# A change to a kernel

A Trainium2 kernel in Tile for eight cores. Each change is traced through the code before it is run; then its result is given, and at the end why.

## The inputs

From the reference program:

~~~python
kernel_name = 'mk_seq_preln_d1_jaxref_r8_a8cc95'
~~~

The reference program's inputs, by name, type and shape, before any split over the cores:

~~~text
L0_attn_x: bfloat16 [1, 2048, 256]
L0_attn_w_qkv: bfloat16 [384, 256]
L0_attn_w_proj: bfloat16 [256, 256]
L0_attn_q_gain: bfloat16 [16]
L0_ffn_w_router: bfloat16 [256, 8]
L0_ffn_w1: bfloat16 [8, 256, 176]
L0_ffn_w2: bfloat16 [8, 176, 256]
L0_ffn_w3: bfloat16 [8, 256, 176]
L0_ffn_ws1: bfloat16 [256, 352]
L0_ffn_ws2: bfloat16 [352, 256]
L0_ffn_ws3: bfloat16 [256, 352]
~~~

## The kernel

This version passes the check below. Lines that stand in the diff are not repeated here, as marked.

~~~python
import numpy as np
import ml_dtypes
import concourse.bass as bass
import concourse.tile as tile
from concourse import mybir
F32 = mybir.dt.float32
BF16 = mybir.dt.bfloat16
F16 = mybir.dt.float16
ACT = mybir.ActivationFunctionType
ALU = mybir.AluOpType
AX = mybir.AxisListType
T, D, H, KV, HD = 2048, 256, 16, 4, 16
E, F, FS = 8, 176, 352
HID = E * F + FS
NHT = 14
RMS_EPS = 1.1920929e-07
LN_EPS = 1e-5
SHIFT = 6.0
NEG = -30000.0
def input_shard_spec():
    return {}
def _rope():
    inv = (np.float32(1.0) / np.float32(10000.0) ** (np.arange(0, HD, 2, dtype=np.float32) / np.float32(HD))).astype(np.float32)
    fr = np.outer(np.arange(T, dtype=np.float32), inv).astype(np.float32)
    c, s = np.cos(fr).astype(np.float32), np.sin(fr).astype(np.float32)
    return np.concatenate([c, c, s, -s], axis=1)
def kernel(tc, ins, outs):
    nc = tc.nc
    out = outs[0]
    x = ins["L0_attn_x"][0]
    wqkv, wproj, gain = ins["L0_attn_w_qkv"], ins["L0_attn_w_proj"], ins["L0_attn_q_gain"]
    wr, w1, w2, w3 = ins["L0_ffn_w_router"], ins["L0_ffn_w1"], ins["L0_ffn_w2"], ins["L0_ffn_w3"]
    ws1, ws2, ws3 = ins["L0_ffn_ws1"], ins["L0_ffn_ws2"], ins["L0_ffn_ws3"]
    rope = _rope()
    ktab_np = np.ascontiguousarray(rope.reshape(16, 128, 32).transpose(1, 0, 2))
    qtab_np = np.ascontiguousarray(rope.reshape(2, 128, 8, 32).transpose(2, 1, 0, 3))
    ma = np.zeros((8, 128, 128), np.float16)
# ... lines 38 to 49 stand in the diff
    sel[8, E * F:HID] = 1.0
    ktab_d = nc.inline_tensor(ktab_np, name="ktab_c")
    qtab_d = nc.inline_tensor(qtab_np, name="qtab_c")
    ma_d = nc.inline_tensor(ma, name="ma_c")
# ... lines 54 to 62 stand in the diff
        pp = st.enter_context(tc.tile_pool(name="pp", bufs=4))
        ps_s = st.enter_context(tc.tile_pool(name="ps_s", bufs=3, space=bass.MemoryType.PSUM))
# ... lines 65 to 164 stand in the diff
            mv = wk.tile([128, n, 2], F32, name=f"mv{nm}", tag=f"mv{nm}")
            for t in range(n):
                nc.vector.bn_stats(out=bs[:, t, :], in_=src[:, t, :])
                nc.vector.bn_aggr(out=mv[:, t, :], in_=bs[:, t, :])
            return mv
        def mm_u(o, xTt, cols, n0, n1):
            for k in range(2):
                nc.tensor.matmul(out=o, lhsT=xTt[:, k, cols], rhs=WT[:, k, n0:n1], start=(k == 0), stop=False)
            for k in range(2):
                nc.tensor.matmul(out=o, lhsT=xTt[:, k, cols], rhs=MU[:, n0:n1], start=False, stop=(k == 1))
        def rope_into(eng, dst, kn, tab, n, hh, nm):
            a = wk.tile([128, n, hh, 16], F32, name=f"ra{nm}", tag=f"ra{nm}")
            b = wk.tile([128, n, hh, 16], F32, name=f"rb{nm}", tag=f"rb{nm}")
# ... lines 178 to 278 stand in the diff
            for t in range(2):
                pt = ps_m.tile([128, 2, 128], BF16, name="ptp", tag="m")
# ... lines 281 to 319 stand in the diff
            nc.vector.reciprocal(out=sg[:], in_=sg[:])
            cs = wk.tile([128, 1], F32, name="cs", tag="cs")
# ... lines 322 to 333 stand in the diff
                cp = pool.tile([128, 4, 128], F32, name="cp", tag=tg)
# ... lines 335 to 384 stand in the diff
            cc.remote_dma_broadcast_einops(every[:], o_sb[:], remote_sem=recv, repeat="R p b f -> S p b R f")
            cc.wait_inc(recv, 16, acquire=[every[:]])
        ov = out[0].rearrange("(b p c) d -> p b (c d)", b=2, p=128, c=8)
        nc.sync.dma_start(out=ov, in_=every.rearrange("p b c f -> p b (c f)"))
~~~

## The check

Each version is built for the chip and then run in the instruction-level simulator with its race detector on. The run must end, and the outputs must be finite and agree with the reference within bounds. A version can fail by a data race, a semaphore race, a deadlock, NaN or inf, wrong values, a read of memory that it has not written, or a refusal by the build. The simulator fills memory that was never written with NaN and refuses most reads of bytes that still belong to an earlier tile. Tile gives a tile its slot at its first write; tiles of one tag take their slots in the order in which the code first writes them, while other ready work may be reordered; a deadlock over slots is found when the kernel is built.

## Change 1, to the kernel above

~~~diff
--- before.py
+++ after.py
@@ -38,12 +38,10 @@
     mb = np.zeros((128, 4, 16), np.float16)
     kk = np.arange(128)
     for c in range(8):
-        for h in range(4):
-            for j in range(16):
-                ma[c, 32 * h + j] = np.where(kk > 8 * j + c, NEG, 0.0)
-    for h in range(4):
         for j in range(16):
-            mb[32 * h + j, :, j] = 1.0
+            ma[c, j] = np.where(kk > 8 * j + c, NEG, 0.0)
+    for j in range(16):
+        mb[j, :, j] = 1.0
     sel = np.zeros((9, NHT * 128), ml_dtypes.bfloat16)
     for e in range(E):
         sel[e, e * F:(e + 1) * F] = 1.0
@@ -54,9 +52,10 @@
     mb_d = nc.inline_tensor(mb, name="mb_c")
     sel_d = nc.inline_tensor(sel, name="sel_c")
     idh_d = nc.inline_tensor(np.eye(128, dtype=np.float16), name="idh_c")
+    idf_d = nc.inline_tensor(np.eye(128, dtype=np.float32), name="idf_c")
     idb_d = nc.inline_tensor(np.eye(128).astype(ml_dtypes.bfloat16), name="idb_c")
-    pid = nc.sync.partition_id()
     from contextlib import ExitStack
+    ET = mybir.EngineType
     with ExitStack() as st:
         cst = st.enter_context(tc.tile_pool(name="cst", bufs=1))
         wk = st.enter_context(tc.tile_pool(name="wk", bufs=2))
@@ -65,100 +64,112 @@
         ps_m = st.enter_context(tc.tile_pool(name="ps_m", bufs=1, space=bass.MemoryType.PSUM))
         ps_y = st.enter_context(tc.tile_pool(name="ps_y", bufs=1, space=bass.MemoryType.PSUM))
         w_sb = cst.tile([128, 3, 256], BF16, name="w_sb")
-        nc.sync.dma_start(out=w_sb[:], in_=wqkv.rearrange("(t p) d -> p t d", p=128))
         xT = [cst.tile([128, 2, 512], BF16, name=f"xT{c}") for c in range(4)]
         xt = [cst.tile([128, 4, 256], BF16, name=f"xt{c}") for c in range(4)]
         x_own = cst.tile([128, 2, 256], BF16, name="x_own")
         idh = cst.tile([128, 128], F16, name="idh")
         idb = cst.tile([128, 128], BF16, name="idb")
-        nc.scalar.dma_start(out=xt[0][:], in_=x[0:512, :].rearrange("(t p) d -> p t d", p=128))
-        nc.sync.dma_start_transpose(out=xT[0][:], in_=x[0:512, :])
-        nc.gpsimd.dma_start(out=idb[:], in_=idb_d[:, :])
-        nc.gpsimd.dma_start(out=idh[:], in_=idh_d[:, :])
+        idf = cst.tile([128, 128], F32, name="idf")
+        qtab = cst.tile([128, 2, 32], F32, name="qtab")
+        ktab = cst.tile([128, 16, 32], F32, name="ktab")
+        mas = cst.tile([128, 128], F16, name="mas")
+        mbs = cst.tile([128, 4, 16], F16, name="mbs")
+        gq = cst.tile([128, 16], BF16, name="gq")
+        wp_sb = cst.tile([128, 2, 256], BF16, name="wp_sb")
+        wr_sb = cst.tile([128, 2, 8], BF16, name="wr_sb")
+        sel_sb = cst.tile([9, NHT * 128], BF16, name="sel_sb")
+        w1_sb = cst.tile([128, 2, NHT * 128], BF16, name="w1_sb")
+        w3_sb = cst.tile([128, 2, NHT * 128], BF16, name="w3_sb")
+        w2_sb = cst.tile([128, NHT, 256], BF16, name="w2_sb")
+        wv = wqkv.rearrange("(t p) d -> p t d", p=128)
         xv = x.rearrange("(b p c) d -> c p b d", b=2, p=128, c=8)
-        nc.sync.dma_start(out=x_own[:], in_=xv[bass.ds(pid, 1)].rearrange("o p b d -> (o p) b d"))
-        qtab = cst.tile([128, 2, 32], F32, name="qtab")
-        nc.sync.dma_start(out=qtab[:], in_=qtab_d[bass.ds(pid, 1)].rearrange("o p b d -> (o p) b d"))
-        mas = cst.tile([128, 128], F16, name="mas")
-        nc.sync.dma_start(out=mas[:], in_=ma_d[bass.ds(pid, 1)].rearrange("o p k -> (o p) k"))
-        ktab = cst.tile([128, 16, 32], F32, name="ktab")
-        nc.scalar.dma_start(out=ktab[:], in_=ktab_d[:, :, :])
-        gq = cst.tile([128, 16], BF16, name="gq")
-        nc.scalar.dma_start(out=gq[:], in_=gain[:].partition_broadcast(128))
-        mbs = cst.tile([128, 4, 16], F16, name="mbs")
-        nc.scalar.dma_start(out=mbs[:], in_=mb_d[:, :, :])
-        for c in range(1, 4):
-            nc.sync.dma_start_transpose(out=xT[c][:], in_=x[512 * c:512 * (c + 1), :])
-            nc.scalar.dma_start(out=xt[c][:], in_=x[512 * c:512 * (c + 1), :].rearrange("(t p) d -> p t d", p=128))
-        wp_sb = cst.tile([128, 2, 256], BF16, name="wp_sb")
-        nc.gpsimd.dma_start(out=wp_sb[:], in_=wproj.rearrange("(t p) d -> p t d", p=128))
-        wr_sb = cst.tile([128, 2, 8], BF16, name="wr_sb")
-        nc.gpsimd.dma_start(out=wr_sb[:], in_=wr.rearrange("(k p) e -> p k e", p=128))
-        sel_sb = cst.tile([9, NHT * 128], BF16, name="sel_sb")
-        nc.gpsimd.dma_start(out=sel_sb[:], in_=sel_d[:, :])
-        w1_sb = cst.tile([128, 2, HID], BF16, name="w1_sb")
-        w3_sb = cst.tile([128, 2, HID], BF16, name="w3_sb")
-        w2_sb = cst.tile([128, NHT, 256], BF16, name="w2_sb")
-        for wsb, we, wsh in ((w1_sb, w1, ws1), (w3_sb, w3, ws3)):
-            for k in range(2):
-                nc.sync.dma_start(out=wsb[:, k, 0:E * F].rearrange("p (e f) -> p e f", e=E),
-                                  in_=we[:, 128 * k:128 * (k + 1), :].rearrange("e p f -> p e f"))
-            nc.sync.dma_start(out=wsb[:, :, E * F:], in_=wsh.rearrange("(k p) f -> p k f", p=128))
-        nc.sync.dma_start(out=w2_sb[:, 0:11, :], in_=w2[:, :, :].flatten_outer_dims().rearrange("(t p) d -> p t d", p=128))
-        nc.sync.dma_start(out=w2_sb[:, 11:13, :], in_=ws2[0:256, :].rearrange("(t p) d -> p t d", p=128))
-        nc.sync.dma_start(out=w2_sb[0:96, 13, :], in_=ws2[256:352, :])
+        with tc.manual_schedule(engines={ET.SP}):
+            nc.scalar.preload_act_table_set("natural_log_exp_and_others")
+            nc.sync.dma_start(out=w_sb[:, 2, :], in_=wv[:, 2, :])
+            nc.scalar.dma_start(out=idb[:], in_=idb_d[:, :])
+            nc.sync.dma_start_transpose(out=xT[0][:], in_=x[0:512, :])
+            nc.scalar.dma_start(out=xt[0][:], in_=x[0:512, :].rearrange("(t p) d -> p t d", p=128))
+            pid = nc.sync.partition_id()
+            nc.sync.dma_start(out=w_sb[:, 0:2, :], in_=wv[:, 0:2, :])
+            nc.sync.dma_start(out=x_own[:], in_=xv[bass.ds(pid, 1)].rearrange("o p b d -> (o p) b d"))
+            nc.scalar.dma_start(out=ktab[:], in_=ktab_d[:, :, :])
+            nc.scalar.dma_start(out=idh[:], in_=idh_d[:, :])
+            nc.sync.dma_start(out=qtab[:], in_=qtab_d[bass.ds(pid, 1)].rearrange("o p b d -> (o p) b d"))
+            nc.scalar.dma_start(out=gq[:], in_=gain[:].partition_broadcast(128))
+            nc.sync.dma_start(out=mas[:], in_=ma_d[bass.ds(pid, 1)].rearrange("o p k -> (o p) k"))
+            nc.sync.dma_start_transpose(out=xT[1][:], in_=x[512:1024, :])
+            nc.sync.dma_start(out=mbs[:], in_=mb_d[:, :, :])
+            nc.sync.dma_start(out=xt[1][:], in_=x[512:1024, :].rearrange("(t p) d -> p t d", p=128))
+            nc.sync.dma_start(out=wp_sb[:], in_=wproj.rearrange("(t p) d -> p t d", p=128))
+            for c in range(2, 4):
+                nc.sync.dma_start_transpose(out=xT[c][:], in_=x[512 * c:512 * (c + 1), :])
+                nc.sync.dma_start(out=xt[c][:], in_=x[512 * c:512 * (c + 1), :].rearrange("(t p) d -> p t d", p=128))
+            nc.sync.dma_start(out=wr_sb[:], in_=wr.rearrange("(k p) e -> p k e", p=128))
+            nc.sync.dma_start(out=idf[:], in_=idf_d[:, :])
+            nc.sync.dma_start(out=sel_sb[:], in_=sel_d[:, :])
+            for wsb, we, wsh in ((w1_sb, w1, ws1), (w3_sb, w3, ws3)):
+                for k in range(2):
+                    nc.sync.dma_start(out=wsb[:, k, 0:E * F].rearrange("p (e f) -> p e f", e=E),
+                                      in_=we[:, 128 * k:128 * (k + 1), :].rearrange("e p f -> p e f"))
+                nc.sync.dma_start(out=wsb[:, :, E * F:HID], in_=wsh.rearrange("(k p) f -> p k f", p=128))
+            nc.sync.dma_start(out=w2_sb[:, 0:11, :], in_=w2[:, :, :].flatten_outer_dims().rearrange("(t p) d -> p t d", p=128))
+            nc.sync.dma_start(out=w2_sb[:, 11:13, :], in_=ws2[0:256, :].rearrange("(t p) d -> p t d", p=128))
+            nc.sync.dma_start(out=w2_sb[0:96, 13, :], in_=ws2[256:352, :])
         ones = cst.tile([128, 128], BF16, name="ones")
-        nc.vector.memset(ones[:], 1.0)
         kpad = cst.tile([128, 16, 4, 32], F16, name="kpad")
         qpad = cst.tile([128, 2, 4, 4, 32], F16, name="qpad")
         vt = cst.tile([128, 16, 4, 17], F16, name="vt")
-        nc.gpsimd.memset(kpad[:], 0.0)
-        nc.gpsimd.memset(qpad[:], 0.0)
+        QTb = cst.tile([128, 2, 4, 4, 128], F16, name="QTb")
+        lneps = cst.tile([128, 1], F32, name="lneps")
+        nc.vector.memset(ones[:], 1.0)
+        nc.vector.memset(kpad[:], 0.0)
+        nc.vector.memset(kpad[:, :, :, 16:17], 1.0)
+        nc.vector.memset(QTb[:, 0], 0.0)
+        nc.gpsimd.memset(qpad[:, 0], 0.0)
         nc.gpsimd.memset(vt[:, :, :, 16:17], 1.0)
-        nc.gpsimd.memset(kpad[:, :, :, 16:17], 1.0)
+        nc.gpsimd.memset(lneps[:], LN_EPS)
         pdiag = [cst.tile([128, 16, 128], F16, name=f"pd{i}") for i in range(8)]
         for i in range(1, 8):
             nc.gpsimd.memset(pdiag[i][:, :, 0:16 * i], 0.0)
-        lneps = cst.tile([128, 1], F32, name="lneps")
-        nc.vector.memset(lneps[:], LN_EPS)
-        def rsqrt(o, i):
-            nc.scalar.activation(out=o, in_=i, func=ACT.Ln)
+        nc.gpsimd.memset(qpad[:, 1], 0.0)
+        nc.gpsimd.memset(QTb[:, 1], 0.0)
+        nc.gpsimd.memset(w1_sb[:, :, HID:], 0.0)
+        nc.gpsimd.memset(w3_sb[:, :, HID:], 0.0)
+        nc.gpsimd.memset(w2_sb[96:128, 13, :], 0.0)
+        def rsqrt(o, i, **kw):
+            nc.scalar.activation(out=o, in_=i, func=ACT.Ln, **kw)
             nc.scalar.activation(out=o, in_=o, func=ACT.Exp, scale=-0.5)
-        def ternary(src, nt, nm):
-            sb = cst.tile([128, nt * 2], BF16, name=f"{nm}_sb")
-            sf = cst.tile([128, nt * 2], F32, name=f"{nm}_sf")
-            thr = cst.tile([128, nt * 2], F32, name=f"{nm}_thr")
-            nthr = cst.tile([128, nt * 2], F32, name=f"{nm}_nthr")
+        def ternary(eng, src, n, nm):
+            sb = cst.tile([128, n * 2], BF16, name=f"{nm}_sb")
+            sf = cst.tile([128, n * 2], F32, name=f"{nm}_sf")
+            thr = cst.tile([128, n * 2], BF16, name=f"{nm}_thr")
+            nthr = cst.tile([128, n * 2], BF16, name=f"{nm}_nthr")
             sv = src.rearrange("p t (g k) -> p (t g) k", g=2)
             nc.vector.tensor_reduce(out=sf[:], in_=sv, axis=AX.X, op=ALU.add, apply_absolute_value=True)
             nc.vector.tensor_scalar(out=sb[:], in0=sf[:], scalar1=1.0 / 128, scalar2=1e-8, op0=ALU.mult, op1=ALU.max)
-            nc.vector.tensor_copy(out=sf[:], in_=sb[:])
-            nc.vector.tensor_scalar(out=thr[:], in0=sf[:], scalar1=257.0 / 512, scalar2=None, op0=ALU.mult)
-            nc.vector.tensor_scalar(out=nthr[:], in0=sf[:], scalar1=-257.0 / 512, scalar2=None, op0=ALU.mult)
-            a = cst.tile([128, nt, 256], BF16, name=f"{nm}_a")
-            b = cst.tile([128, nt, 256], BF16, name=f"{nm}_b")
-            wt = cst.tile([128, nt, 256], BF16, name=f"{nm}_wt")
-            av, bv = a.rearrange("p t (g k) -> p (t g) k", g=2), b.rearrange("p t (g k) -> p (t g) k", g=2)
-            for t in reversed(range(nt)):
-                for g in range(2):
-                    i = t * 2 + g
-                    nc.vector.tensor_scalar(out=av[:, i, :], in0=sv[:, i, :], scalar1=thr[:, i:i + 1], scalar2=sf[:, i:i + 1], op0=ALU.is_gt, op1=ALU.mult)
-                    nc.vector.tensor_scalar(out=bv[:, i, :], in0=sv[:, i, :], scalar1=nthr[:, i:i + 1], scalar2=sf[:, i:i + 1], op0=ALU.is_lt, op1=ALU.mult)
-                nc.vector.tensor_tensor(out=wt[:, t, :], in0=a[:, t, :], in1=b[:, t, :], op=ALU.subtract)
+            nc.vector.tensor_scalar(out=thr[:], in0=sb[:], scalar1=0.5, scalar2=None, op0=ALU.mult)
+            nc.vector.tensor_scalar(out=nthr[:], in0=sb[:], scalar1=-0.5, scalar2=None, op0=ALU.mult)
+            a = cst.tile([128, n * 2, 128], BF16, name=f"{nm}_a")
+            b = cst.tile([128, n * 2, 128], BF16, name=f"{nm}_b")
+            wt = cst.tile([128, n, 256], BF16, name=f"{nm}_wt")
+            bc = lambda s: s[:, :, None].to_broadcast([128, n * 2, 128])
+            nc.vector.tensor_tensor(out=a[:], in0=sv, in1=bc(thr), op=ALU.is_gt)
+            nc.vector.tensor_tensor(out=b[:], in0=sv, in1=bc(nthr), op=ALU.is_lt)
+            eng.tensor_tensor(out=a[:], in0=a[:], in1=b[:], op=ALU.subtract)
+            eng.tensor_tensor(out=wt.rearrange("p t (g k) -> p (t g) k", g=2), in0=a[:], in1=bc(sb), op=ALU.mult)
             return wt
-        wt = ternary(w_sb[:], 3, "tq")
         WT = cst.tile([128, 2, 384], BF16, name="WT")
         MU = cst.tile([128, 384], F16, name="MU")
-        def wT_rows(t):
-            pt = ps_s.tile([128, 2, 128], BF16, name="pt", tag="s")
-            for k in range(2):
-                nc.tensor.transpose(out=pt[:, k, :], in_=wt[:, t, 128 * k:128 * (k + 1)], identity=idb[:])
-            nc.vector.tensor_copy(out=WT[:, :, 128 * t:128 * (t + 1)], in_=pt[:])
-            pm = ps_s.tile([128, 128], F32, name="pm", tag="s")
-            for k in range(2):
-                nc.tensor.matmul(out=pm[:], lhsT=ones[:], rhs=WT[:, k, 128 * t:128 * (t + 1)], start=(k == 0), stop=(k == 1))
-            nc.scalar.mul(out=MU[:, 128 * t:128 * (t + 1)], in_=pm[:], mul=-1.0 / 256)
-        wT_rows(2)
+        def wT_rows(wt, t, n):
+            for s in range(n):
+                pt = ps_s.tile([128, 2, 128], BF16, name="pt", tag="s")
+                for k in range(2):
+                    nc.tensor.transpose(out=pt[:, k, :], in_=wt[:, s, 128 * k:128 * (k + 1)], identity=idb[:])
+                nc.scalar.copy(out=WT[:, :, 128 * (t + s):128 * (t + s + 1)], in_=pt[:])
+            pm = ps_s.tile([128, 128 * n], F32, name="pm", tag="s")
+            for k in range(2):
+                nc.tensor.matmul(out=pm[:], lhsT=ones[:], rhs=WT[:, k, 128 * t:128 * (t + n)], start=(k == 0), stop=(k == 1))
+            nc.scalar.mul(out=MU[:, 128 * t:128 * (t + n)], in_=pm[:], mul=-1.0 / 256)
         KT = cst.tile([128, 16, 128], F16, name="KT")
         def stats(src, n, nm):
             bs = wk.tile([128, n, 6], F32, name=f"bs{nm}", tag=f"bs{nm}")
@@ -178,101 +189,92 @@
             cc = tab[:, :, None, 0:16].to_broadcast([128, n, hh, 16])
             s1 = tab[:, :, None, 16:24].to_broadcast([128, n, hh, 8])
             s2 = tab[:, :, None, 24:32].to_broadcast([128, n, hh, 8])
-            eng.tensor_tensor(out=a[:], in0=kn[:], in1=cc, op=ALU.mult)
+            eng.tensor_tensor(out=a[:], in0=kn, in1=cc, op=ALU.mult)
             eng.tensor_tensor(out=b[:, :, :, 0:8], in0=kn[:, :, :, 8:16], in1=s1, op=ALU.mult)
             eng.tensor_tensor(out=b[:, :, :, 8:16], in0=kn[:, :, :, 0:8], in1=s2, op=ALU.mult)
             eng.tensor_tensor(out=dst, in0=a[:], in1=b[:], op=ALU.add)
-        def kv_chunk(c):
-            eng = nc.vector if c == 0 else nc.gpsimd
+        def kv_chunk(c, pool, tg, early):
+            kv = pool.tile([128, 4, 128], F32, name="kv", tag=tg)
+            for t in range(2):
+                mm_u(kv[:, t, :], xT[c], slice(128 * t, 128 * (t + 1)), 256, 384)
+            if not early:
+                yield
+            for t in range(2, 4):
+                mm_u(kv[:, t, :], xT[c], slice(128 * t, 128 * (t + 1)), 256, 384)
             mv = stats(xt[c], 4, "k")
-            kv = ps_m.tile([128, 4, 128], F32, name="kv", tag="m")
-            for t in range(4):
-                mm_u(kv[:, t, :], xT[c], slice(128 * t, 128 * (t + 1)), 256, 384)
+            ev = wk.tile([128, 4], F32, name="ev", tag="evk")
+            arg = wk.tile([128, 4, 5], F32, name="arg", tag="argk")
+            nc.vector.tensor_scalar(out=ev[:], in0=mv[:, :, 1], scalar1=LN_EPS, scalar2=RMS_EPS, op0=ALU.add, op1=ALU.mult)
+            nc.vector.tensor_scalar(out=arg[:, :, 4], in0=mv[:, :, 1], scalar1=LN_EPS, scalar2=1.0 / 256, op0=ALU.add, op1=ALU.mult)
+            yield
+            kv4 = kv[:, :, 0:64].rearrange("p t (h d) -> p t h d", h=4)
             sq = wk.tile([128, 4, 64], F32, name="sq", tag="sqk")
             nc.scalar.activation(out=sq[:], in_=kv[:, :, 0:64], func=ACT.Square)
             ss = wk.tile([128, 4, 4], F32, name="ss", tag="ssk")
             nc.vector.tensor_reduce(out=ss[:], in_=sq.rearrange("p t (h d) -> p t h d", h=4), axis=AX.X, op=ALU.add)
-            arg = wk.tile([128, 4, 5], F32, name="arg", tag="argk")
-            ev = wk.tile([128, 4], F32, name="ev", tag="evk")
-            nc.vector.tensor_scalar(out=ev[:], in0=mv[:, :, 1], scalar1=LN_EPS, scalar2=RMS_EPS, op0=ALU.add, op1=ALU.mult)
             nc.vector.scalar_tensor_tensor(out=arg[:, :, 0:4], in0=ss[:], scalar=1.0 / 16, in1=ev[:, :, None].to_broadcast([128, 4, 4]), op0=ALU.mult, op1=ALU.add)
-            nc.vector.tensor_scalar(out=arg[:, :, 4], in0=mv[:, :, 1], scalar1=LN_EPS, scalar2=1.0 / 256, op0=ALU.add, op1=ALU.mult)
+            yield
             rs = wk.tile([128, 4, 5], F32, name="rs", tag="rsk")
             rsqrt(rs[:], arg[:])
-            kn = wk.tile([128, 4, 4, 16], F32, name="kn", tag="kn")
-            nc.vector.tensor_tensor(out=kn[:], in0=kv[:, :, 0:64].rearrange("p t (h d) -> p t h d", h=4),
-                                    in1=rs[:, :, 0:4, None].to_broadcast([128, 4, 4, 16]), op=ALU.mult)
+            kb = rs[:, :, 0:4, None].to_broadcast([128, 4, 4, 16])
+            kdst = kpad[:, 4 * c:4 * c + 4, :, 0:16]
+            if early:
+                kr = wk.tile([128, 4, 4, 16], F32, name="kr", tag="kr")
+                rope_into(nc.vector, kr[:], kv4, ktab[:, 4 * c:4 * c + 4, :], 4, 4, "k")
+                nc.vector.tensor_tensor(out=kdst, in0=kr[:], in1=kb, op=ALU.mult)
+            else:
+                kn = wk.tile([128, 4, 4, 16], F32, name="kn", tag="kn")
+                nc.vector.tensor_tensor(out=kn[:], in0=kv4, in1=kb, op=ALU.mult)
+                rope_into(nc.gpsimd, kdst, kn[:], ktab[:, 4 * c:4 * c + 4, :], 4, 4, "k")
             nc.vector.tensor_tensor(out=vt[:, 4 * c:4 * c + 4, :, 0:16], in0=kv[:, :, 64:128].rearrange("p t (h d) -> p t h d", h=4),
                                     in1=rs[:, :, 4:5, None].to_broadcast([128, 4, 4, 16]), op=ALU.mult)
-            rope_into(eng, kpad[:, 4 * c:4 * c + 4, :, 0:16], kn, ktab[:, 4 * c:4 * c + 4, :], 4, 4, "k")
-            ktp = ps_m.tile([128, 4, 128], F16, name="ktp", tag="m")
+            yield
+            if not early:
+                yield
+                yield
+            ktp = pool.tile([128, 4, 128], F16, name="ktp", tag=tg)
             for t in range(4):
                 nc.tensor.transpose(out=ktp[:, t, :], in_=kpad[:, 4 * c + t, :, :].rearrange("p h d -> p (h d)"), identity=idh[:])
-            nc.vector.tensor_copy(out=KT[:, 4 * c:4 * c + 4, :], in_=ktp[:])
-        kv_chunk(0)
-        wT_rows(0)
-        wT_rows(1)
+            (nc.scalar.copy if early else nc.vector.tensor_copy)(out=KT[:, 4 * c:4 * c + 4, :], in_=ktp[:])
         g4 = cst.tile([128, 16], F32, name="g4")
-        nc.vector.tensor_scalar(out=g4[:], in0=gq[:], scalar1=0.25, scalar2=None, op0=ALU.mult)
-        gabs = cst.tile([128, 16], F32, name="gabs")
-        nc.scalar.activation(out=gabs[:], in_=gq[:], func=ACT.Abs)
-        for b in range(2):
-            nc.vector.tensor_scalar(out=qpad[:, b, :, :, 16].rearrange("p g h -> p h g"), in0=gabs.rearrange("p (h g) -> p h g", h=4),
-                                    scalar1=-4.0, scalar2=SHIFT, op0=ALU.mult, op1=ALU.add)
-        QT = cst.tile([128, 2, 4, 128], F16, name="QT")
+        gsh = cst.tile([128, 16], F32, name="gsh")
         xoT = cst.tile([128, 2, 256], BF16, name="xoT")
-        def q_block(b):
-            po = ps_s.tile([128, 2, 128], BF16, name="po", tag="s")
+        def q_block(b, pool, tg, early):
+            po = pool.tile([128, 2, 128], BF16, name="po", tag=tg)
             for k in range(2):
                 nc.tensor.transpose(out=po[:, k, :], in_=x_own[:, b, 128 * k:128 * (k + 1)], identity=idb[:])
-            nc.vector.tensor_copy(out=xoT[:, :, 128 * b:128 * (b + 1)], in_=po[:])
+            (nc.scalar.copy if early else nc.vector.tensor_copy)(out=xoT[:, :, 128 * b:128 * (b + 1)], in_=po[:])
             mv = stats(x_own[:, b:b + 1, :], 1, "q")
-            qp = ps_s.tile([128, 256], F32, name="qp", tag="s")
+            ev = wk.tile([128, 1], F32, name="evq", tag="evq")
+            nc.vector.tensor_scalar(out=ev[:], in0=mv[:, 0, 1:2], scalar1=LN_EPS, scalar2=RMS_EPS, op0=ALU.add, op1=ALU.mult)
+            nc.vector.tensor_copy(out=qpad[:, b, :, :, 16].rearrange("p g h -> p h g"), in_=gsh.rearrange("p (h g) -> p h g", h=4))
+            yield
+            qp = pool.tile([128, 256], F32, name="qp", tag=tg)
             mm_u(qp[:], xoT, slice(128 * b, 128 * (b + 1)), 0, 256)
+            yield
             sq = wk.tile([128, 256], F32, name="sqq", tag="sqq")
             nc.scalar.activation(out=sq[:], in_=qp[:], func=ACT.Square)
             ss = wk.tile([128, 16], F32, name="ssq", tag="ssq")
             nc.vector.tensor_reduce(out=ss[:], in_=sq.rearrange("p (h d) -> p h d", h=16), axis=AX.X, op=ALU.add)
-            ev = wk.tile([128, 1], F32, name="evq", tag="evq")
-            nc.vector.tensor_scalar(out=ev[:], in0=mv[:, 0, 1:2], scalar1=LN_EPS, scalar2=RMS_EPS, op0=ALU.add, op1=ALU.mult)
             nc.vector.tensor_scalar(out=ss[:], in0=ss[:], scalar1=1.0 / 16, scalar2=ev[:], op0=ALU.mult, op1=ALU.add)
+            yield
             rsqrt(ss[:], ss[:])
             nc.vector.tensor_tensor(out=ss[:], in0=ss[:], in1=g4[:], op=ALU.mult)
-            qn = wk.tile([128, 1, 16, 16], F32, name="qn", tag="qn")
-            nc.vector.tensor_tensor(out=qn[:, 0], in0=qp.rearrange("p (h d) -> p h d", h=16), in1=ss[:, :, None].to_broadcast([128, 16, 16]), op=ALU.mult)
-            qr = wk.tile([128, 1, 16, 16], F16, name="qr", tag="qr")
-            rope_into(nc.vector, qr[:], qn, qtab[:, b:b + 1, :], 1, 16, "q")
-            nc.vector.tensor_copy(out=qpad[:, b, :, :, 0:16].rearrange("p g h d -> p h g d"), in_=qr[:, 0].rearrange("p (h g) d -> p h g d", h=4))
-            qt = ps_s.tile([128, 4, 128], F16, name="qt", tag="s")
+            qr = wk.tile([128, 1, 16, 16], F32, name="qr", tag="qr")
+            rope_into(nc.vector, qr[:], qp[:, None, :].rearrange("p o (h d) -> p o h d", h=16), qtab[:, b:b + 1, :], 1, 16, "q")
+            nc.vector.tensor_tensor(out=qpad[:, b, :, :, 0:16].rearrange("p g h d -> p h g d"), in0=qr[:, 0].rearrange("p (h g) d -> p h g d", h=4),
+                                    in1=ss.rearrange("p (h g) -> p h g", h=4)[:, :, :, None].to_broadcast([128, 4, 4, 16]), op=ALU.mult)
+            yield
+            if not early:
+                yield
+            qt = pool.tile([128, 4, 128], F16, name="qt", tag=tg)
             for g in range(4):
                 nc.tensor.transpose(out=qt[:, g, :], in_=qpad[:, b, g, :, :].rearrange("p h d -> p (h d)"), identity=idh[:])
-            nc.vector.tensor_copy(out=QT[:, b], in_=qt[:])
-        q_block(0)
-        def attn_tile(b, t, yps, first, last):
-            i = t - 8 * b
-            diag = i >= 0
-            lo = 16 * i if diag else 0
-            pt = pdiag[i] if diag else pp.tile([128, 16, 128], F16, name="pt", tag="p")
-            for hp in range(2):
-                sp = ps_s.tile([128, 2, 4, 128], F32, name="sp", tag="s")
-                for h2 in range(2):
-                    h = 2 * hp + h2
-                    nc.tensor.matmul(out=sp[:, h2, :, lo:128], lhsT=KT[32 * h:32 * h + 17, t, :], rhs=QT[32 * h:32 * h + 17, b, :, lo:128],
-                                     start=True, stop=not diag, skip_group_check=True)
-                    if diag:
-                        nc.tensor.matmul(out=sp[:, h2, :, lo:lo + 16], lhsT=mas[32 * h:32 * h + 16, :], rhs=mbs[32 * h:32 * h + 16, :, :],
-                                         start=False, stop=True, skip_group_check=True)
-                nc.scalar.activation(out=pt[:, 8 * hp:8 * hp + 8, lo:128], in_=sp[:, :, :, lo:128].rearrange("p a g q -> p (a g) q"), func=ACT.Exp)
-            for hh in range(16):
-                nc.tensor.matmul(out=yps[:, hh, :], lhsT=pt[:, hh, :], rhs=vt[:, t, hh // 4, :], start=(first and hh == 0), stop=last, skip_group_check=True)
-        def attn_norm(b, yps):
-            rden = wk.tile([128, 16], F32, name="rden", tag="rden")
-            nc.vector.reciprocal(out=rden[:], in_=yps[:, :, 16])
-            yn = wk.tile([128, 16, 16], F16, name="yn", tag="yn")
-            nc.vector.tensor_tensor(out=yn[:], in0=yps[:, :, 0:16], in1=rden[:, :, None].to_broadcast([128, 16, 16]), op=ALU.mult)
-            return yn
+            for h in range(4):
+                eng = nc.scalar.copy if early and h % 2 else nc.vector.tensor_copy
+                eng(out=QTb[32 * h:32 * h + 32, b, h], in_=qt[32 * h:32 * h + 32])
         WpT = cst.tile([128, 2, 256], BF16, name="WpT")
-        wtp = ternary(wp_sb[:], 2, "tp")
+        wrc = cst.tile([128, 2, 8], F32, name="wrc")
         x1 = cst.tile([128, 2, 256], F32, name="x1")
         o_sb = cst.tile([128, 2, 256], BF16, name="o_sb")
         def wp_prep():
@@ -281,39 +283,92 @@
                 for k in range(2):
                     nc.tensor.transpose(out=pt[:, k, :], in_=wtp[:, t, 128 * k:128 * (k + 1)], identity=idb[:])
                 nc.vector.tensor_copy(out=WpT[:, :, 128 * t:128 * (t + 1)], in_=pt[:])
-        def post(b, yn, pool, tg):
+                yield
+            pw = ps_m.tile([128, 8], F32, name="pw", tag="m")
+            for k in range(2):
+                nc.tensor.matmul(out=pw[:], lhsT=ones[:], rhs=wr_sb[:, k, :], start=(k == 0), stop=(k == 1))
+            for k in range(2):
+                nc.vector.scalar_tensor_tensor(out=wrc[:, k, :], in0=pw[:], scalar=-1.0 / 256, in1=wr_sb[:, k, :], op0=ALU.mult, op1=ALU.add)
+            yield
+        yps = [None, None]
+        sps, pts = {}, {}
+        def scores(b, t, hp):
+            i = t - 8 * b
+            diag = i >= 0
+            lo = 16 * i if diag else 0
+            sp = ps_s.tile([128, 2, 4, 128], F32, name="sp", tag="s")
+            for h2 in range(2):
+                h = 2 * hp + h2
+                nc.tensor.matmul(out=sp[:, h2, :, lo:128], lhsT=KT[:, t, :], rhs=QTb[:, b, h, :, lo:128],
+                                 start=True, stop=not diag, skip_group_check=True)
+                if diag:
+                    nc.tensor.matmul(out=sp[:, h2, :, lo:lo + 16], lhsT=mas[:], rhs=mbs[:],
+                                     start=False, stop=True, skip_group_check=True)
+            sps[b, t, hp] = sp
+        def expo(b, t, hp):
+            i = t - 8 * b
+            lo = 16 * i if i >= 0 else 0
+            if hp == 0:
+                pts[b, t] = pdiag[i] if i >= 0 else pp.tile([128, 16, 128], F16, name="pt", tag="p")
+            sp = sps.pop((b, t, hp))
+            nc.scalar.activation(out=pts[b, t][:, 8 * hp:8 * hp + 8, lo:128], in_=sp[:, :, :, lo:128].rearrange("p a g q -> p (a g) q"), func=ACT.Exp)
+        def av(b, t, hp):
+            if t == 0 and hp == 0:
+                yps[b] = ps_y.tile([128, 16, 17], F32, name=f"y{b}", tag="y")
+            for hh in range(8 * hp, 8 * hp + 8):
+                nc.tensor.matmul(out=yps[b][:, hh, :], lhsT=pts[b, t][:, hh, :], rhs=vt[:, t, hh // 4, :],
+                                 start=(t == 0 and hh == 0), stop=(t == 8 * b + 7), skip_group_check=True)
+        def attn_norm(b):
+            rden = wk.tile([128, 16], F32, name="rden", tag="rden")
+            nc.vector.reciprocal(out=rden[:], in_=yps[b][:, :, 16])
+            yn = wk.tile([128, 16, 16], F16, name="yn", tag="yn")
+            nc.vector.tensor_tensor(out=yn[:], in0=yps[b][:, :, 0:16], in1=rden[:, :, None].to_broadcast([128, 16, 16]), op=ALU.mult)
+            return yn
+        def post(b, yn, pool, tg, tail):
             junk = wk.tile([128, 256], F32, name="junk", tag="junk")
             ssy = wk.tile([128, 1], F32, name="ssy", tag="ssy")
             nc.scalar.activation(out=junk[:], in_=yn.rearrange("p h d -> p (h d)"), func=ACT.Square, accum_out=ssy[:])
             nc.vector.tensor_scalar(out=ssy[:], in0=ssy[:], scalar1=1.0 / 256, scalar2=RMS_EPS * 256, op0=ALU.mult, op1=ALU.add)
-            rsqrt(ssy[:], ssy[:])
             yt = pool.tile([128, 2, 128], F16, name="ytp", tag=tg)
             for k in range(2):
                 nc.tensor.transpose(out=yt[:, k, :], in_=yn[:, 8 * k:8 * k + 8, :].rearrange("p h d -> p (h d)"), identity=idh[:])
             yT = wk.tile([128, 2, 128], F16, name="yT", tag="yT")
             nc.vector.tensor_copy(out=yT[:], in_=yt[:])
+            yield
+            rsqrt(ssy[:], ssy[:])
             pr = pool.tile([128, 256], F32, name="pr", tag=tg)
             for k in range(2):
                 nc.tensor.matmul(out=pr[:], lhsT=yT[:, k, :], rhs=WpT[:, k, :], start=(k == 0), stop=(k == 1))
             nc.vector.scalar_tensor_tensor(out=x1[:, b, :], in0=pr[:], scalar=ssy[:], in1=x_own[:, b, :], op0=ALU.mult, op1=ALU.add)
             mv = stats(x1[:, b:b + 1, :], 1, "l")
+            yield
+            yield
+            x1p = pool.tile([128, 2, 128], F32, name="x1p", tag=tg)
+            for k in range(2):
+                nc.tensor.transpose(out=x1p[:, k, :], in_=x1[:, b, 128 * k:128 * (k + 1)], identity=idf[:])
             r2 = wk.tile([128, 1], F32, name="r2", tag="r2")
-            nc.scalar.activation(out=r2[:], in_=mv[:, 0, 1:2], func=ACT.Ln, bias=lneps[:])
-            nc.scalar.activation(out=r2[:], in_=r2[:], func=ACT.Exp, scale=-0.5)
+            rsqrt(r2[:], mv[:, 0, 1:2], bias=lneps[:])
             hl = wk.tile([128, 256], F16, name="hl", tag="hl")
             nc.vector.tensor_scalar(out=hl[:], in0=x1[:, b, :], scalar1=mv[:, 0, 0:1], scalar2=r2[:], op0=ALU.subtract, op1=ALU.mult)
+            x1T = wk.tile([128, 2, 128], F32, name="x1T", tag="x1T")
+            (nc.scalar.copy if tail else nc.vector.tensor_copy)(out=x1T[:], in_=x1p[:])
+            nr2 = wk.tile([128, 1], F32, name="nr2", tag="nr2")
+            nc.vector.tensor_scalar(out=nr2[:], in0=r2[:], scalar1=-1.0, scalar2=None, op0=ALU.mult)
+            yield
             ht = pool.tile([128, 2, 128], F16, name="htp", tag=tg)
             for k in range(2):
                 nc.tensor.transpose(out=ht[:, k, :], in_=hl[:, 128 * k:128 * (k + 1)], identity=idh[:])
             hT = wk.tile([128, 2, 128], F16, name="hT", tag="hT")
             nc.vector.tensor_copy(out=hT[:], in_=ht[:])
+            yield
             lg = pool.tile([128, 8], F32, name="lg", tag=tg)
             for k in range(2):
-                nc.tensor.matmul(out=lg[:], lhsT=hT[:, k, :], rhs=wr_sb[:, k, :], start=(k == 0), stop=(k == 1))
+                nc.tensor.matmul(out=lg[:], lhsT=x1T[:, k, :], rhs=wrc[:, k, :], start=(k == 0), stop=(k == 1))
+            yield
+            sg = wk.tile([128, 8], F32, name="sg", tag="sg")
+            nc.scalar.activation(out=sg[:], in_=lg[:], func=ACT.Exp, scale=nr2[:])
             lgs = wk.tile([128, 8], F32, name="lgs", tag="lgs")
             nc.vector.tensor_copy(out=lgs[:], in_=lg[:])
-            sg = wk.tile([128, 8], F32, name="sg", tag="sg")
-            nc.scalar.activation(out=sg[:], in_=lgs[:], func=ACT.Exp, scale=-1.0)
             mx = wk.tile([128, 8], F32, name="mx", tag="mx")
             nc.vector.max(out=mx[:], in_=lgs[:])
             nc.vector.tensor_scalar(out=sg[:], in0=sg[:], scalar1=1.0, scalar2=None, op0=ALU.add)
@@ -322,12 +377,16 @@
             nc.vector.scalar_tensor_tensor(out=sg[:], in0=lgs[:], scalar=mx[:, 1:2], in1=sg[:], op0=ALU.is_ge, op1=ALU.mult, accum_out=cs[:])
             nc.vector.reciprocal(out=cs[:], in_=cs[:])
             cb = wk.tile([128, 16], BF16, name="cb", tag="cb")
-            nc.gpsimd.memset(cb[:, 8:16], 0.5)
-            nc.vector.tensor_scalar(out=cb[:, 0:8], in0=sg[:], scalar1=cs[:], scalar2=0.5, op0=ALU.mult, op1=ALU.mult)
+            half = 1.0 if tail else 0.5
+            nc.gpsimd.memset(cb[:, 8:16], half)
+            nc.vector.tensor_scalar(out=cb[:, 0:8], in0=sg[:], scalar1=cs[:], scalar2=half, op0=ALU.mult, op1=ALU.mult)
+            yield
+            yield
             ct = pool.tile([16, 128], BF16, name="ctp", tag=tg)
             nc.tensor.transpose(out=ct[:], in_=cb[:], identity=idb[:])
             cT = wk.tile([9, 128], BF16, name="cT", tag="cT")
             nc.vector.tensor_copy(out=cT[:], in_=ct[0:9, :])
+            yield
             cbc = wk.tile([128, NHT, 128], BF16, name="cbc", tag="cbc")
             for g in range(4):
                 n = min(4, NHT - 4 * g)
@@ -335,50 +394,83 @@
                 for s in range(n):
                     m = 4 * g + s
                     nc.tensor.matmul(out=cp[:, s, :], lhsT=sel_sb[:, 128 * m:128 * (m + 1)], rhs=cT[:], start=True, stop=True)
-                nc.vector.tensor_copy(out=cbc[:, 4 * g:4 * g + n, :], in_=cp[:, 0:n, :])
+                (nc.scalar.copy if tail else nc.vector.tensor_copy)(out=cbc[:, 4 * g:4 * g + n, :], in_=cp[:, 0:n, :])
+                yield
             hb = wk.tile([128, NHT, 128], BF16, name="hb", tag="hb")
             for m2 in range(7):
                 ab = pool.tile([128, 2, 2, 128], F32, name="ab", tag=tg)
                 for s in range(2):
                     m = 2 * m2 + s
-                    M = 128 if m < 13 else 96
                     for q, wsb in enumerate((w1_sb, w3_sb)):
                         for k in range(2):
-                            nc.tensor.matmul(out=ab[0:M, q, s, :], lhsT=wsb[:, k, 128 * m:128 * m + M], rhs=hT[:, k, :],
+                            nc.tensor.matmul(out=ab[:, q, s, :], lhsT=wsb[:, k, 128 * m:128 * m + 128], rhs=hT[:, k, :],
                                              start=(k == 0), stop=(k == 1))
+                yield
                 th = wk.tile([128, 2, 128], F16, name="th", tag="th")
-                t1 = wk.tile([128, 2, 128], F32, name="t1", tag="t1")
-                for (r0, r1, s0, s1) in (((0, 128, 0, 2),) if m2 < 6 else ((0, 128, 0, 1), (0, 96, 1, 2))):
-                    ps, ss = slice(r0, r1), slice(s0, s1)
-                    nc.scalar.activation(out=th[ps, ss], in_=ab[ps, 0, ss], func=ACT.Tanh, scale=0.5)
-                    nc.vector.scalar_tensor_tensor(out=t1[ps, ss], in0=th[ps, ss], scalar=1.0, in1=ab[ps, 0, ss], op0=ALU.add, op1=ALU.mult)
-                    nc.vector.tensor_tensor(out=t1[ps, ss], in0=t1[ps, ss], in1=ab[ps, 1, ss], op=ALU.mult)
-                    nc.vector.tensor_tensor(out=hb[ps, 2 * m2 + s0:2 * m2 + s1], in0=t1[ps, ss], in1=cbc[ps, 2 * m2 + s0:2 * m2 + s1], op=ALU.mult)
+                t1 = wk.tile([128, 2, 128], F16, name="t1", tag="t1")
+                if tail:
+                    nc.scalar.activation(out=th[:], in_=ab[:, 0], func=ACT.Silu)
+                    nc.vector.tensor_tensor(out=t1[:], in0=th[:], in1=ab[:, 1], op=ALU.mult)
+                else:
+                    nc.scalar.activation(out=th[:], in_=ab[:, 0], func=ACT.Tanh, scale=0.5)
+                    t0 = wk.tile([128, 2, 128], F32, name="t0", tag="t0")
+                    nc.vector.scalar_tensor_tensor(out=t0[:], in0=th[:], scalar=1.0, in1=ab[:, 0], op0=ALU.add, op1=ALU.mult)
+                    nc.vector.tensor_tensor(out=t1[:], in0=t0[:], in1=ab[:, 1], op=ALU.mult)
+                (nc.vector if tail else nc.gpsimd).tensor_tensor(out=hb[:, 2 * m2:2 * m2 + 2], in0=t1[:], in1=cbc[:, 2 * m2:2 * m2 + 2], op=ALU.mult)
+                yield
+            if not tail:
+                yield
+                yield
             y2 = pool.tile([128, 256], F32, name="y2", tag=tg)
             for m in range(NHT):
-                M = 128 if m < 13 else 96
-                nc.tensor.matmul(out=y2[:], lhsT=hb[0:M, m, :], rhs=w2_sb[0:M, m, :], start=(m == 0), stop=(m == NHT - 1))
+                nc.tensor.matmul(out=y2[:], lhsT=hb[:, m, :], rhs=w2_sb[:, m, :], start=(m == 0), stop=(m == NHT - 1))
             nc.vector.tensor_tensor(out=o_sb[:, b, :], in0=y2[:], in1=x1[:, b, :], op=ALU.add)
-        y0 = ps_y.tile([128, 16, 17], F32, name="y0", tag="y")
-        for t in range(8):
-            attn_tile(0, t, y0, t == 0, t == 7)
-            if t == 1:
-                kv_chunk(1)
-            if t == 3:
-                q_block(1)
-            if t == 4:
-                kv_chunk(2)
-            if t == 6:
-                wp_prep()
-        yn0 = attn_norm(0, y0)
-        kv_chunk(3)
-        y1 = ps_y.tile([128, 16, 17], F32, name="y1", tag="y")
-        for t in range(16):
-            attn_tile(1, t, y1, t == 0, t == 15)
-            if t == 3:
-                post(0, yn0, ps_m, "m")
-        yn1 = attn_norm(1, y1)
-        post(1, yn1, ps_s, "s")
+        def drain(g):
+            for _ in g:
+                pass
+        wtk = ternary(nc.vector, w_sb[:, 2:3, :], 1, "tk")
+        wT_rows(wtk, 2, 1)
+        gk = kv_chunk(0, ps_s, "s", True)
+        next(gk)
+        nc.vector.tensor_scalar(out=g4[:], in0=gq[:], scalar1=0.25, scalar2=None, op0=ALU.mult)
+        nc.vector.tensor_scalar(out=gsh[:], in0=gq[:], scalar1=4.0, scalar2=None, op0=ALU.mult)
+        nc.vector.scalar_tensor_tensor(out=gsh[:], in0=gq[:], scalar=-4.0, in1=gsh[:], op0=ALU.mult, op1=ALU.min)
+        nc.vector.tensor_scalar(out=gsh[:], in0=gsh[:], scalar1=SHIFT, scalar2=None, op0=ALU.add)
+        wtq = ternary(nc.vector, w_sb[:, 0:2, :], 2, "tq")
+        wT_rows(wtq, 0, 2)
+        gqb = q_block(0, ps_s, "s", True)
+        next(gqb)
+        drain(gk)
+        drain(gqb)
+        wtp = ternary(nc.gpsimd, wp_sb[:], 2, "tp")
+        from collections import deque
+        steps = [(b, t, hp) for b in range(2) for t in range(8 * b + 8) for hp in range(2)]
+        fill = deque([kv_chunk(1, ps_m, "m", False), q_block(1, ps_m, "m", False), wp_prep(),
+                      kv_chunk(2, ps_m, "m", False), kv_chunk(3, ps_m, "m", False)])
+        def unit():
+            while fill:
+                try:
+                    next(fill[0])
+                    return
+                except StopIteration:
+                    fill.popleft()
+        with tc.manual_schedule(engines={ET.PE, ET.Activation}):
+            scores(*steps[0])
+            scores(*steps[1])
+            for n, s in enumerate(steps):
+                expo(*s)
+                if n + 2 < len(steps):
+                    scores(*steps[n + 2])
+                if n >= 1:
+                    av(*steps[n - 1])
+                    if steps[n - 1] == (0, 7, 1):
+                        fill.append(post(0, attn_norm(0), ps_m, "m", False))
+                unit()
+            av(*steps[-1])
+            while fill:
+                unit()
+            nc.scalar.preload_act_table_set("natural_log_exp_and_others")
+            drain(post(1, attn_norm(1), ps_s, "s", True))
         every = cst.tile([128, 2, 8, 256], BF16, name="every")
         with tc.collective(replica_groups=[list(range(8))], shared_outs=[every[:]], sems=1) as cc:
             (recv,) = cc.sems
~~~

### Trace

1. The diff, hunk by hunk.
 - Masks: `ma[c, j]` and `mb[j, :, j]` now fill rows 0..15 only.
 - `idf_d` is added, and `partition_id()` moves into the load block.
 - Loads: their `cst` tiles are declared first, the loads sit under `manual_schedule(engines={ET.SP})`, and `w1_sb`/`w3_sb` widen to 1792 columns.
 - Memsets: `QTb` [128,2,4,4,128] is new, and pads are zeroed for `w1_sb`, `w3_sb`, `w2_sb`.
 - `ternary` takes an engine and broadcasts; `wT_rows(wt, t, n)` batches the mean matmul.
 - `kv_chunk` and `q_block` become generators with pool and tag arguments; `QT` becomes block-diagonal `QTb`.
 - Attention splits into `scores`, `expo`, `av` over (b, t, hp).
 - `post` becomes a generator, with `x1T`, `wrc` and a Silu tail.
 - The driver steps a `fill` deque through `unit()` inside a manual schedule of PE and Activation.

2. Masks. Does contracting over 128 rows keep the sum? `lhsT=mas[:]`, `rhs=mbs[:]`: rows 16..127 are zero in both, and row j gives the NEG column for query j. The product equals the former 16-row one. `mas` and `mbs` are loaded whole, so this is sound.

3. Block-diagonal scores. `QTb[32 * h:32 * h + 32, b, h]` takes [32,4,128] from `qt[32 * h:32 * h + 32]`; the shapes match. Other rows come from `memset(QTb[:, 0], 0.0)` and `memset(QTb[:, 1], 0.0)`. Rows 17..31 of each head are zero through the `qpad` and `kpad` memsets, and row 16 pairs `kpad[..., 16:17] = 1.0` with `gsh`. min(-4g, 4g) is -4|g|, then SHIFT is added, as before. Values agree.

4. Padded FFN. Block 13 has real columns up to HID = 1760, so 32 pad columns per k, zeroed by `memset(w1_sb[:, :, HID:], 0.0)` and its `w3_sb` twin. `w2_sb[96:128, 13, :]` is zeroed too. The pad rows of `hb` are 0 times finite values, and the new 128-wide matmul reads only written bytes.

5. PSUM slots. `sp` is 4096 bytes, two banks; three slots take six banks, plus one each for `ps_m` and `ps_y`: eight. In trip n, `expo(n)` precedes `scores(n+2)`; live tiles are n, n+1, n+2, and n-1 was consumed by the preceding expo. Three slots suffice. For `ps_y`, `y1` is first written by `av(1,0,0)` at n=17, after `attn_norm(0)` was issued at n=16, so its release does not lie behind it. `ps_m` has one slot, but only `fill[0]` advances, so `kv` is read by the `vt` line before `ktp` is written. No slot cycle appears here.

6. Early part. `gk` holds one `ps_s` slot while `wT_rows(wtq, 0, 2)` cycles others. The readers of `kv` need only Vector and ScalarE work that does not depend on those tiles, and that region is outside the PE/Activation manual schedule. Chunk 0 is then finished by `drain(gk)`, and `drain(gqb)` writes `QTb[:, 0]`. So KT blocks 0..3 are written before the main loop.

7. Does each `scores` come after the code that writes its KT block? Tile orders accesses by their order in the code, so a read issued before its write gets no wait on that write. `steps[i]` for b=0 is (0, i//2, i%2), so `steps[8]` = (0,4,0), the first reader of `KT[:, 4, :]`. It is issued in trip n=6 by `scores(*steps[n + 2])`, before that trip's `unit()`.

8. When does `kv_chunk(1, ps_m, "m", False)` write KT? Its yields with early False: after the first two `mm_u` (1), after `arg` (2), after the `scalar_tensor_tensor` into arg (3), after `vt` (4), and two more under `if not early` (5, 6). Only the seventh `next` reaches `ktp` and the copy to `KT[:, 4 * c:4 * c + 4, :]`.

9. Running `unit()`: n=0 is call 1 (first yield), n=1 call 2, n=2 call 3, n=3 call 4, n=4 call 5, n=5 call 6 (the sixth yield). Trip n=6 does `expo(0,3,0)`, `scores(0,4,0)`, `av(0,2,1)`, then call 7. The KT copy of chunk 1 is thus issued after `scores(0,4,0)` has read `KT[:, 4, :]`.

10. Is there any other writer of those bytes? `KT = cst.tile([128, 16, 128], F16, name="KT")` gets no memset; printed writes are only the copy at the end of each `kv_chunk`. No extra `unit()` call precedes the loop. PE is also held to code order, so a later hoist of the transposes cannot help; Tile would rather hold the KT copy behind the earlier read. The matmul takes never-written SBUF as its stationary operand on every schedule.

11. Other deadlines, briefly. `scores(0,4,1)` is issued at n=7, after the copy. `vt` chunk 1 is written by call 4 at n=3, long before `av(0,4,0)` at n=9. `q_block(1)` starts at n=6 and ends with call 6 at n=11, before `scores(1,0,0)` at n=14. `wp_prep` fills n=11..13; `kv_chunk(2)` runs n=14..20 and its first reader, step 32, is issued at n=30. `kv_chunk(3)` ends at n=26, its reader at n=38. Only chunk 1 is late, by one trip.

12. The tail. `lg` uses fp32 `x1T` and `wrc`; the mean subtraction lies in `wrc`, and positive `r2` leaves the top-two order unchanged. The new `activation(..., scale=nr2[:])` is a legal per-partition operand, as the Trainium skill's ScalarE page allows scale as a [128,1] pointer. No fault is seen there.

13. Weighing. The early read of `KT[:, 4, :]` is certain on every schedule and comes before any output exists. It would be met as a read of never-written memory. The forecast is a failure by an unwritten read.

Verdict before the run: it reads memory that it has not written, or goes out of bounds (chance of passing: 5 in 100).

### Result

The version read memory that it had not written, or went out of bounds.

~~~text
concourse.bass_interp.WorkerFailure: Worker process crashed during simulation: 1 (exit code 1), 2 (exit code 1), 3 (exit code 1), 4 (exit code 1), 5 (exit code 1), 6 (exit code 1), 7 (exit code 1), 8 (exit code 1)
Worker 1 raised RuntimeError: Attempt to read data for sbuf tensor KT_208 (id: 46) accessed memory that's uninitialized
(The other workers' errors are in this exception's `raised`, and on stderr.)
~~~

## Trying a fix

Step 9 found this fault: the uninitialized `KT_208` read reported by worker 1 fits `scores(0,4,0)` at n=6, ahead of call 7. The repair must supply one earlier `unit()`; placed before the loop, it keeps every yield and the order within each trip.

~~~diff
--- before.py
+++ after.py
@@ -458,4 +458,5 @@
             scores(*steps[0])
             scores(*steps[1])
+            unit()
             for n, s in enumerate(steps):
                 expo(*s)
~~~

Call 7 now falls in trip n=5, so the copy to `KT[:, 4:8, :]` precedes `scores(0,4,0)`. All other fill work also moves one trip earlier, and `post` is still appended at n=16, behind `wp_prep`. PSUM tiles and slots stay the same in number. The remaining risk is a value or race fault in the second block or the Silu tail, which the crash hid; the trace found none. Chance of passing: 85 in 100.

The patched version passed the check.

The pass confirms that one `unit()` ahead of the loop closes the early read, and that the Silu tail and the second block hold in the simulator; the patched version was not run on a chip. It cures the fault: the first two matmul groups of `kv_chunk(1)` now stand in the PE order before `scores(0,1,0)`, and each later call of the fill work comes one trip sooner. An earlier `unit()` is not the only repair, though the text before the run says that it must be supplied: removing one of the two late yields before `ktp` would also put the copy of chunk 1 in trip n=5, by the same count; this is untested.

## Why change 1 failed

A dependency follows code order, so a read placed first gets no wait on a later copy. `KT` has no memset, and `drain(gk)` filled blocks 0 to 3 only. Before the change, `kv_chunk(1)` was called whole after t == 1, which put all of chunk 1 ahead of tile 4. By the code a chip would be harmed too: the matmul would take whatever SBUF holds as keys for tile 4, first half of the heads.

The trace in hindsight. The forecast of the failure was right, by the real cause. Steps 7 to 10 decided it and hold. The other deadlines of step 11 also stand on a recount, and in the patched version each comes one trip sooner: `q_block(1)` is done at n=10 against n=14, chunk 2 at n=19 against n=30, chunk 3 at n=25 against n=38. The patched version's pass settles, for the simulator, the doubts closed in steps 2 to 4, 6 and 12, since those lines are unchanged in it. For step 5, the failing version itself got through the build, where a deadlock over slots would have been found. No second fault showed.

To carry over. When a producer becomes a generator advanced one yield per loop trip, count its yields to the write and compare that call's place in the trip with the first prefetched read, which here is issued two steps ahead.
